# A change to a kernel

A Trainium2 kernel in raw Bass. Each change is traced through the code before it is run; then its result is given, and at the end why.

## The inputs

From the reference program:

~~~python
kernel_name = 'mk_flamingo_gated_d2_seqx_r8_aa52e5'
~~~

The reference program's inputs, by name, type and shape:

~~~text
x: float32 [32, 128, 128]
ctx_1024: float32 [32, 77, 128]
mask_BxSxS2_ik1: int32 [32, 128, 77]
mask_BxS2_bf0: bool [32, 77]
g_xattn: float32 [2]
g_ffn: float32 [2]
L0_xattn_Wq: float32 [128, 128]
L0_xattn_bq: float32 [128]
L0_xattn_Wk: float32 [128, 128]
L0_xattn_bk: float32 [128]
L0_xattn_Wv: float32 [128, 128]
L0_xattn_bv: float32 [128]
L0_xattn_ln_gamma: float32 [128]
L0_xattn_ln_beta: float32 [128]
L0_ffn_up: float32 [8, 256, 128]
L0_ffn_gate: float32 [8, 256, 128]
L0_ffn_down: float32 [8, 128, 256]
L0_ffn_router: float32 [8, 128]
L0_ffn_w_up_s: float32 [256, 128]
L0_ffn_w_gate_s: float32 [256, 128]
L0_ffn_w_down_s: float32 [128, 256]
L1_xattn_Wq: float32 [128, 128]
L1_xattn_bq: float32 [128]
L1_xattn_Wk: float32 [128, 128]
L1_xattn_bk: float32 [128]
L1_xattn_Wv: float32 [128, 128]
L1_xattn_bv: float32 [128]
L1_xattn_Wo: float32 [128, 128]
L1_xattn_bo: float32 [128]
L1_xattn_logit_scale: float32 [16]
L1_xattn_bias_table: float32 [257, 16]
L1_ffn_tile_sigs: float32 [8, 128]
L1_ffn_W: float32 [8, 128, 128]
L1_ffn_b: float32 [8, 128]
~~~

## The kernel

This version passes the check below. Parts that the changes do not touch are left out, as marked.

~~~python
from contextlib import ExitStack
import concourse.bass as bass
import numpy as np
from concourse import mybir
F32 = mybir.dt.float32
BF16 = mybir.dt.bfloat16
I32 = mybir.dt.int32
U32 = mybir.dt.uint32
U8 = mybir.dt.uint8
ALU = mybir.AluOpType
ACT = mybir.ActivationFunctionType
AX = mybir.AxisListType
# ... lines 13 to 15 left out
SK = 77
# ... lines 17 to 32 left out
PAIR = 2
NG = B // PAIR
QB = 8
NQ = B // QB
# ... lines 37 to 47 left out
ACT_SHARED = {("norm2", 0): (0, 4), ("xTs", 0): (4, 5), ("qs", 0): (5, 6), ("xTs", 1): (6, 7), ("pe0", 2): (7, 8)}
# ... lines 49 to 64 left out
C_FIRST = C_SEG + E * (QB + 1)
# ... lines 66 to 70 left out
def constants():
# ... lines 72 to 77 left out
    c[:, C_SEG:C_FIRST] = np.arange(E * (QB + 1)) % (QB + 1) != 0
# ... lines 79 to 99 left out
def wait(eng, sem, value):
    if isinstance(value, int) and value <= 0:
        return
    eng.wait_ge(sem, value)
# ... lines 104 to 118 left out
def written_out(n, stages):
    first = min(lag for _, lag in stages)
    for turn in range(n + max(lag for _, lag in stages) - first):
        for stage, lag in stages:
            item = turn - (lag - first)
            if 0 <= item < n:
                stage(item)
# ... lines 126 to 137 left out
def build(nc, a, out):
    with ExitStack() as ctx:
# ... lines 140 to 210 left out
        QH = [sb(f"QH{u}", [128, E, QB + 1]) for u in range(2)]
        upto = [sb(f"upto{u}", [128, E, QB + 1]) for u in range(2)]
# ... lines 213 to 224 left out
def everything(nc, sb, sem, sems, bank, a, out, m):
# ... lines 226 to 229 left out
    with nc.Block() as block:
# ... lines 231 to 241 left out
        def _(pe):
            h["pe_program"](pe)
            f["pe_program"](pe, h["s"]["wh"])
# ... lines 245 to 289 left out
def attend_0(nc, sb, sem, sems, bank, a, m, f, units):
# ... lines 291 to 308 left out
    xT = [halves(units["hT"][0][u], 0) for u in two]
    sm = [sb(f"sm{u}", [128, PAIR, SK]) for u in two]
# ... lines 311 to 324 left out
    best = sb("best", [128, QB])
    cand = sb("cand", [128, QB, E])
    where = sb("where", [128, E, QB])
    slotf = sb("slotf", [128, QB])
# ... lines 329 to 332 left out
    logit = bLG[:, 0:QB * E].rearrange("p (b e) -> p b e", b=QB)
    place = lambda q: (bLG if q == NQ - 1 else bMK if q == NQ - 2 else bSC)[:, 2 * S:2 * S + E * QB].rearrange("p (e b) -> p e b", e=E)
    s = sems("a", "w0 cen pe0 act0 stat var rs q xT xTs v v0 v1 mkr mk mb sc sm mx ex pT pTs u umv "
                  "iv inv z zg xmv inv1 xn1 xT2 xT2s lg sh cum rk wh slot")
# ... lines 337 to 341 left out
    spread = lambda t: t.rearrange("p (o d) -> p o d", o=1).to_broadcast([128, PAIR, D])
    late = [
        (m["padRi"][:, :], a["pad"].rearrange("(o n) -> o n", o=1).to_broadcast([128, B * SK])),
        (sorted_x[E * REGION:E * REGION + 512], a["spare"][E:E + 4].rearrange("t p d -> (t p) d")),
        (sorted_x[E * REGION + 512:E * REGION + DUMPS * 128], a["spare"][E:E + DUMPS - 4].rearrange("t p d -> (t p) d")),
        *[(m["wgu"][:, 2 * k:2 * k + 2, :], a["wgu"][:, 2 * k:2 * k + 2, :]) for k in range(E // 2)],
        *[(m["wdn"][:, 4 * k:4 * k + 4, :], a["wdn"][:, 4 * k:4 * k + 4, :]) for k in range(E // 4)],
        (m["w2"][:, :, :], a["w2"]), (m["b2"][:, :], a["b2"]),
    ]
    n_late = len(late)
    def sp_program(sp):
        def rows(k):
            sp.dma_start(X[:, PIECES[k]:PIECES[k + 1], :],
                         a["x"][PIECES[k]:PIECES[k + 1]].rearrange("b s d -> s b d")).then_inc(s_x[k], 16)
        def load(g):
            wait(sp, s["mkr"], g - 5)
            wait(sp, s["v"], g - 5)
            sp.dma_start(ctxT[g % 6][:, :], a["ctxT"][:, g, :]).then_inc(l_ctx[g % 6], 16)
            wait(sp, s["mb"], g - 2)
            sp.dma_start(mask[g % 3][:, :, :], a["mask"][:, pair(g), :]).then_inc(l_mask[g % 3], 16)
        rows(0)
        load(0)
        rows(1)
        load(1)
        rows(2)
        load(2)
        rows(3)
        load(3)
        rows(4)
        load(4)
        load(5)
        rows(5)
        load(6)
        sp.dma_start(m["wc"][:, :], a["wc"]).then_inc(m["s_wc"], 16)
        load(7)
        sp.dma_start(m["wide_qk"], bass.AP(tensor=a["table"].tensor, offset=128,
                                           ap=[[a["table"].shape[1], NH], [-1, 128], [1, SK]])).then_inc(m["s_window"], 16)
        for g in range(8, NG):
            load(g)
            sp.dma_start(*late[g - 8]).then_inc(s_late, 16)
        for dst, src in late[NG - 8:]:
            sp.dma_start(dst, src).then_inc(s_late, 16)
        sp.wait_ge(m["s_window"], 16)
        sp.dma_start(m["biasQ"][:, :, :], m["wide_qk"].rearrange("h q k -> q h k")).then_inc(m["s_bias"], 16)
    def pe_program(pe):
        pe.wait_ge(m["s_wa"], 16)
        nc.tensor.matmul(bMK[:, D + 1:D + 2], wkT, cols[:, 0:1], start=True, stop=True)
        pe.wait_ge(s["cen"], 2)
        nc.tensor.matmul(bMK[:, D + 2:D + 3], bv1B[:, :], cols[:, 1:2], start=True, stop=True)
        pe.wait_ge(s["cen"], 5)
        nc.tensor.matmul(bMK[:, 0:D], wkT, wqT, start=True, stop=True)
        nc.tensor.matmul(bMK[:, D:D + 1], wqT, cols[:, 1:2], start=True, stop=True).then_inc(s["pe0"], 1)
        pe.wait_ge(m["s_id"], 16)
        pe.wait_ge(s["act0"], 4)
        def rows_T(g):
            if g == 0 or piece_of(g) != piece_of(g - 1):
                pe.wait_ge(s_x[piece_of(g)], 16)
            wait(pe, s["xTs"], g)
            for b in range(PAIR):
                last = nc.tensor.transpose(bXT[:, b * 128:b * 128 + 128], X[:, PAIR * g + b, :], ident)
            last.then_inc(s["xT"], 1)
        def values(g):
            if g == 0:
                pe.wait_ge(m["s_wb"], 16)
            wait(pe, s["v1"], g)
            for b in range(PAIR):
                last = nc.tensor.matmul(bV[0:SK, b * 2 * D:(b + 1) * 2 * D], ctxT[g % 6][:, b * SK:(b + 1) * SK],
                                        wv01, start=True, stop=True)
            last.then_inc(s["v"], 1)
        def keys(g):
            pe.wait_ge(l_ctx[g % 6], 16 * (g // 6 + 1))
            wait(pe, s["mk"], g)
            nc.tensor.matmul(bMK[:, 0:PK], wqk[:, :], ctxT[g % 6][:, :], start=True, stop=True)
            if g == 0:
                pe.wait_ge(m["s_wb"], 16)
                pe.wait_ge(s["w0"], 2)
            nc.tensor.matmul(bMK[:, PK:2 * PK], wk1, ctxT[g % 6][:, :], start=True, stop=True)
            nc.tensor.matmul(BIAS, uqB[:, :], ctxT[g % 6][:, :], start=True, stop=False)
            pe.wait_ge(s["mb"], g + 1)
            nc.tensor.matmul(BIAS, identb[:, :], mb[g % 2][:, :, :].rearrange("p b k -> p (b k)"),
                             start=False, stop=True).then_inc(s["mkr"], 1)
        def scores(g):
            wait(pe, s["sm"], g)
            wait(pe, s["wh"], 2 * ((g - 11) // (QB // PAIR)) + 1)
            pe.wait_ge(s["xTs"], g + 1)
            pe.wait_ge(s["mk"], g + 1)
            for b in range(PAIR):
                last = nc.tensor.matmul(bSC[:, b * SK:(b + 1) * SK], xT[g % 2][:, b, :], M[g % 2][:, b * SK:(b + 1) * SK],
                                        start=True, stop=True)
            last.then_inc(s["sc"], 1)
        def probs_T(g):
            pe.wait_ge(s["ex"], g + 1)
            wait(pe, s["pTs"], g)
            for b in range(PAIR):
                last = nc.tensor.transpose(bPT[0:SK, b * 128:b * 128 + 128], P[g % 2][:, b, :], ident)
            last.then_inc(s["pT"], 1)
        def weigh(g):
            pe.wait_ge(s["pTs"], g + 1)
            pe.wait_ge(s["v0"], g + 1)
            wait(pe, s["z"], g - 1)
            for b in range(PAIR):
                last = nc.tensor.matmul(U[g % 2][:, b, :], PT[g % 2][:, b, :], V0[g % 2][:, b, :], start=True, stop=True)
            last.then_inc(s["u"], 1)
# ... lines 445 to 451 stand in the diff
        def ranked(q):
            pe.wait_ge(s["cum"], q + 1)
            nc.tensor.matmul(place(q), ones[:, :], upto[q % 2][:, :, 1:QB + 1], start=True, stop=False)
            nc.tensor.matmul(place(q), tri, QH[q % 2][:, :, 1:QB + 1], start=False, stop=True).then_inc(s["rk"], 1)
        def ranks(g):
            q, i = divmod(g, QB // PAIR)
            if i == QB // PAIR - 1 and q < NQ - 1:
                wait(pe, s["sm"], min(g + 7, NG))
                if q == NQ - 2:
                    pe.wait_ge(s["mk"], NG)
                ranked(q)
        def logits(g):
            q, i = divmod(g, QB // PAIR)
            pe.wait_ge(s["xT2s"], g + 1)
            for b in range(PAIR):
                last = nc.tensor.matmul(logit[:, PAIR * i + b, :], XNT[:, PAIR * g + b, :], router, start=True, stop=True)
            last.then_inc(s["lg"], 1)
        def unit(j):
            if j < EARLY:
                if j == 0:
                    pe.wait_ge(m["s_wc"], 16)
                    pe.wait_ge(s["sm"], NG)
                units["gate_up"](pe, j, 0)
                if j == 0:
                    pe.wait_ge(s["v1"], NG)
                units["gate_up"](pe, j, 1)
            if 0 < j <= EARLY:
                if j == 1:
                    pe.wait_ge(s["pTs"], NG)
                    pe.wait_ge(f["s_gate"], 1)
                units["down"](pe, j - 1)
        def warm(n):
            pe.wait_ge(s["v1"], NG)
            for k in range(n):
                nc.tensor.matmul(bV[:, 0:3 * PK], identb[:, :], mb[0][:, :, :].rearrange("p (o b) k -> p o (b k)", o=1)
                                 .to_broadcast([128, 3, PK]), start=True, stop=True)
        def before(table):
            def stage(g):
# ... lines 490 to 497 stand in the diff
        ranked(NQ - 1)
    def act_program(act):
        for dst, src, done in ((m["wa"][:, :], a["wa"], m["s_wa"]), (ident, a["cst"][:, C_IDENT:C_TRI], m["s_id"]),
                               (m["wb"][:, :], a["wb"], m["s_wb"]),
                               (m["rows"][:, :], a["rows"].rearrange("(o n) -> o n", o=1).to_broadcast([128, WR]), m["s_rows"]),
                               (cst[:, C_TRI:C_END], a["cst"][:, C_TRI:C_END], m["s_cst"])):
            act.dma_start(dst, src).then_inc(done, 16)
        act.wait_ge(s["pe0"], 1)
        nc.scalar.activation(uq[:, :], bMK[:, D + 1:D + 2], ACT.Copy).then_inc(s["act0"], 1)
        nc.scalar.activation(c0[:, :], bMK[:, D + 2:D + 3], ACT.Copy, scale=D ** -0.5).then_inc(s["act0"], 1)
        nc.scalar.activation(wqk[:, :], bMK[:, 0:D], ACT.Copy).then_inc(s["act0"], 1)
        nc.scalar.activation(m0[:, :], bMK[:, D:D + 1], ACT.Copy).then_inc(s["act0"], 1)
        act.wait_ge(m["s_rows"], 16)
        nc.scalar.activation(tg[:, :], gates, ACT.Tanh).then_inc(s["act0"], 1)
        nc.scalar.activation(qscale[:, :], cols[:, 4:5], ACT.Exp).then_inc(s["act0"], 1)
        def rows_T(g):
            act.wait_ge(s["xT"], g + 1)
            wait(act, s["sc"], g - 1)
            nc.scalar.activation(xT[g % 2][:, :, :].rearrange("p b s -> p (b s)"), bXT[:, 0:PAIR * S], ACT.Copy).then_inc(s["xTs"], 1)
        def keys(g):
            act.wait_ge(s["mkr"], g + 1)
            wait(act, s["sm"], g - 1)
            nc.scalar.activation(M[g % 2][:, :], bMK[:, 0:PK], ACT.Identity, bias=m0[:, 0:1])
            nc.scalar.activation(K1T[:, pair(g), :], bMK[:, PK:2 * PK].rearrange("p (b k) -> p b k", b=PAIR),
                                 ACT.Identity, bias=cols[:, 3:4])
            nc.scalar.activation(bias[g % 2][:, :, :].rearrange("p b k -> p (b k)"), BIAS, ACT.Identity,
                                 bias=c0[:, 0:1]).then_inc(s["mk"], 1)
        def values_1(g):
            act.wait_ge(s["v0"], g + 1)
            if g == 0:
                act.wait_ge(m["s_moved"], 1)
            src = bV[0:SK, :].rearrange("p (b l h d) -> p b l h d", b=PAIR, l=2, h=NH)
            for b in range(PAIR):
                last = nc.scalar.activation(V1[0:SK, :, PAIR * g + b, :], src[:, b, 1, :, :], ACT.Copy)
            last.then_inc(s["v1"], 1)
        def exps(g):
            act.wait_ge(s["mx"], g + 1)
            wait(act, s["pT"], g - 1)
            for b in range(PAIR):
                i = PAIR * g + b
                last = nc.scalar.activation(P[g % 2][:, b, :], sm[g % 2][:, b, :], ACT.Exp, bias=nmax[:, i:i + 1])
            last.then_inc(s["ex"], 1)
        def probs_T(g):
            act.wait_ge(s["pT"], g + 1)
            wait(act, s["u"], g - 1)
            nc.scalar.activation(PT[g % 2][:, :, :].rearrange("p b s -> p (b s)"), bPT[0:SK, 0:PAIR * S], ACT.Copy).then_inc(s["pTs"], 1)
        def norm1(g):
            act.wait_ge(s["inv1"], g + 1)
            for b in range(PAIR):
                last = nc.scalar.activation(XN[:, PAIR * g + b, 0:D], X[:, PAIR * g + b, :], ACT.Identity,
                                            bias=nb1[g % 2][:, b:b + 1], scale=r1[g % 2][:, b:b + 1])
# ... lines 549 to 562 stand in the diff
        dve.wait_ge(m["s_wa"], 16)
        dve.wait_ge(s["cen"], 1)
        nc.vector.tensor_scalar(bv1B[:, :], ones[:, :], cols[:, 0:1], None, ALU.mult).then_inc(s["cen"], 1)
        nc.vector.tensor_reduce(centre[:, :], wqT, AX.X, ALU.add).then_inc(s["cen"], 1)
        dve.wait_ge(s["cen"], 3)
        nc.vector.tensor_scalar(centre[:, :], centre[:, :], -1.0 / D, None, ALU.mult).then_inc(s["cen"], 1)
        dve.wait_ge(s["cen"], 4)
        nc.vector.tensor_scalar(wqT, wqT, centre[:, 0:1], None, ALU.add).then_inc(s["cen"], 1)
        step = [0]
        def count(ins):
            step[0] += 1
            ins.then_inc(s["stat"], 1)
        def then(ins):
            count(ins)
            dve.wait_ge(s["stat"], step[0])
        def stats(piece):
            dve.wait_ge(s_x[piece], 16)
            for b in range(PIECES[piece], PIECES[piece + 1]):
                last = nc.vector.bn_stats(stats0[:, b, :], X[:, b, :])
            last.then_inc(s["var"], 1)
        dve.wait_ge(s["act0"], 1)
        nc.vector.tensor_scalar(uqB[:, :], ones[:, :], uq[:, 0:1], D ** -0.5, ALU.mult, ALU.mult).then_inc(s["w0"], 1)
        dve.wait_ge(m["s_id"], 16)
        nc.vector.tensor_copy(identb[:, :], ident).then_inc(s["w0"], 1)
        def mask_bias(g):
            dve.wait_ge(l_mask[g % 3], 16 * (g // 3 + 1))
            wait(dve, s["mkr"], g - 1)
            nc.vector.tensor_scalar(mb[g % 2][:, :, :], mask[g % 3][:, :, :], 0.0, NEG, ALU.is_equal, ALU.mult).then_inc(s["mb"], 1)
            if g < 2:
                stats(g)
        def values_0(g):
            dve.wait_ge(s["v"], g + 1)
            wait(dve, s["u"], g - 1)
            if g == 0:
                dve.wait_ge(m["s_rows"], 16)
            src = bV[0:SK, :].rearrange("p (b l d) -> p b l d", b=PAIR, l=2)
            nc.vector.tensor_tensor(V0[g % 2][:, :, 0:D], src[:, :, 0, :],
                                    bv0[0:SK, :].rearrange("p (o d) -> p o d", o=1).to_broadcast([SK, PAIR, D]),
                                    ALU.add).then_inc(s["v0"], 1)
            if g == 0:
                dve.wait_ge(s["act0"], 5)
                for t in (gain, shift):
                    nc.vector.tensor_scalar(t, t, tg[:, 0:1], None, ALU.mult).then_inc(s["w0"], 1)
                dve.wait_ge(m["s_cst"], 16)
                nc.vector.tensor_copy(XN[:, :, D:D + 1], cst[:, C_ROW:C_OWN].rearrange("p (b o) -> p b o", o=1)).then_inc(s["w0"], 1)
                dve.wait_ge(s["w0"], 5)
        def shifted(g):
            dve.wait_ge(s["xT"], g + 1)
            x = X[:, pair(g), :]
            nc.vector.tensor_tensor(x, x, spread(shift), ALU.add).then_inc(s["sh"], 1)
        def masked(g):
            dve.wait_ge(s["sc"], g + 1)
            dve.wait_ge(s["rs"], piece_of(g) + 1)
            wait(dve, s["ex"], g - 1)
            for b in range(PAIR):
                i = PAIR * g + b
                last = nc.vector.scalar_tensor_tensor(out=sm[g % 2][:, b, :], in0=SCO[:, b, :], scalar=rstd0[:, i:i + 1],
                                                      in1=bias[g % 2][:, b, :], op0=ALU.mult, op1=ALU.add)
            last.then_inc(s["sm"], 1)
            dve.wait_ge(s["sm"], g + 1)
            nc.vector.tensor_reduce(nmax[:, pair(g)], sm[g % 2][:, :, :], AX.X, ALU.max, negate=True).then_inc(s["mx"], 1)
            if g + 2 < NG and piece_of(g + 2) != piece_of(g + 1):
                stats(piece_of(g + 2))
        def attend_stats(g):
            u = g % 2
            dve.wait_ge(s["u"], g + 1)
            wait(dve, s["inv"], g - 1)
            for b in range(PAIR):
                last = nc.vector.bn_stats(st[u][:, b, :], U[u][:, b, 0:D])
            count(last)
            nc.vector.tensor_scalar(es[u][:, :], U[u][:, :, D], EPS ** 0.5, None, ALU.mult)
            apart(dve, started)
            dve.wait_ge(s["stat"], step[0])
            for b in range(PAIR):
                last = nc.vector.bn_aggr(mv[u][:, b, :], st[u][:, b, :])
            last.then_inc(s["umv"], 1)
        def centred(g):
            u = g % 2
            dve.wait_ge(s["umv"], g + 1)
            wait(dve, s["zg"], g - 1)
            for b in range(PAIR):
                last = nc.vector.scalar_tensor_tensor(out=z[u][:, b, :], in0=U[u][:, b, 0:D], scalar=mv[u][:, b, 0:1],
                                                      in1=gain, op0=ALU.subtract, op1=ALU.mult)
            last.then_inc(s["z"], 1)
        def residual(g):
            u = g % 2
            dve.wait_ge(s["inv"], g + 1)
            dve.wait_ge(s["sh"], g + 1)
            dve.wait_ge(s["z"], g + 1)
            wait(dve, s["inv1"], g - 1)
            for b in range(PAIR):
                x = X[:, PAIR * g + b, :]
                last = nc.vector.scalar_tensor_tensor(out=x, in0=z[u][:, b, :], scalar=ru[u][:, b:b + 1], in1=x,
                                                      op0=ALU.mult, op1=ALU.add)
            last.then_inc(s["zg"], 1)
            apart(dve, started)
            dve.wait_ge(s["zg"], g + 1)
            for b in range(PAIR):
                last = nc.vector.bn_stats(st1[u][:, b, :], X[:, PAIR * g + b, :])
            count(last)
            apart(dve, started)
            dve.wait_ge(s["stat"], step[0])
            for b in range(PAIR):
                last = nc.vector.bn_aggr(mv1[u][:, b, :], st1[u][:, b, :])
            last.then_inc(s["xmv"], 1)
        def route(g):
            q, i = divmod(g, QB // PAIR)
            if i != QB // PAIR - 1:
                return
            own, flat = QH[q % 2], lambda t: t[:, :, :].rearrange("p e b -> p (e b)")
            over = lambda t: t.rearrange("p (b o) -> p b o", o=1).to_broadcast([128, QB, E])
            dve.wait_ge(s["lg"], g + 1)
            then(nc.vector.tensor_reduce(best[:, :], logit, AX.X, ALU.max))
            then(nc.vector.tensor_tensor(cand[:, :, :], logit, over(best[:, :]), ALU.is_equal))
            then(nc.vector.tensor_tensor(cand[:, :, :], cand[:, :, :],
                                         rankrow.rearrange("p (o e) -> p o e", o=1).to_broadcast([128, QB, E]), ALU.mult))
            then(nc.vector.tensor_reduce(best[:, :], cand[:, :, :], AX.X, ALU.max))
            if q == 0:
                nc.vector.tensor_copy(own[:, :, 0], firsts)
            else:
                nc.vector.tensor_copy(own[:, :, 0], upto[(q - 1) % 2][:, :, QB])
            then(nc.vector.tensor_tensor(own[:, :, 1:QB + 1].rearrange("p e b -> p b e"), cand[:, :, :], over(best[:, :]),
                                         ALU.is_equal))
            nc.vector.tensor_tensor_scan(flat(upto[q % 2]), segments, flat(own), 0.0, ALU.mult, ALU.add).then_inc(s["cum"], 1)
        def slots(g):
            q, i = divmod(g, QB // PAIR)
            if i != QB // PAIR - 1:
                return
            dve.wait_ge(s["rk"], q + 1)
            nc.vector.tensor_tensor(where[:, :, :], place(q), QH[q % 2][:, :, 1:QB + 1], ALU.mult).then_inc(s["wh"], 1)
            dve.wait_ge(s["wh"], 2 * q + 1)
            nc.vector.tensor_reduce(slotf[:, :], where[:, :, :].rearrange("p e b -> p b e"), AX.X, ALU.add).then_inc(s["wh"], 1)
            dve.wait_ge(s["wh"], 2 * q + 2)
            nc.vector.tensor_copy(slot[:, q * QB:(q + 1) * QB], slotf[:, :]).then_inc(s["slot"], 1)
        def unit(j):
            if j == 0:
                dve.wait_ge(m["s_wc"], 16)
                wds = m["wds"]
                nc.vector.tensor_scalar(wds, wds, tg[:, 2:3], None, ALU.mult).then_inc(f["s_gate"], 1)
            if j < EARLY:
                for k in range(HC):
# ... lines 704 to 710 stand in the diff
        nc.vector.tensor_tensor(qbias[:, :], cols[:, 2:3], qscale[:, :], ALU.mult)
    def scatter(pool, b):
        pool.wait_ge(s["slot"], b // QB + 1)
        nc.gpsimd.indirect_dma_start(sorted_x, bass.IndirectOffsetOnAxis(ap=slot[:, b:b + 1], axis=0),
                                     XN[:, b, :], None).then_inc(f["s_scat"], 16)
    def pool_program(pool):
        nc.gpsimd.memset(V1[:, :, :, :], 0.0).then_inc(m["s_moved"], 1)
        nc.gpsimd.memset(power[:, :], -0.5).then_inc(s["q"], 1)
        nc.gpsimd.memset(minus[:, :], -1.0).then_inc(s["q"], 1)
        nc.gpsimd.memset(m["epsD"][:, :], D * EPS).then_inc(s["q"], 1)
        nc.gpsimd.memset(m["quarter"][:, :], D / 4.0).then_inc(s["q"], 1)
        for u in two:
            nc.gpsimd.memset(V0[u][:, :, D:D + 1], 1.0)
        nc.gpsimd.memset(m["onesb"][:, :], 1.0 / 32)
        step = [0]
        def count(ins):
            step[0] += 1
            ins.then_inc(s["iv"], 1)
        def then(ins):
            count(ins)
            pool.wait_ge(s["iv"], step[0])
        def invert(piece):
            k = slice(PIECES[piece], PIECES[piece + 1])
            var, total, st0 = var0[:, k], sum0[:, k], stats0[:, k, :]
            wide = lambda t: m[t][:, 0:1].to_broadcast([128, PIECES[piece + 1] - PIECES[piece]])
            pool.wait_ge(s["var"], piece + 1)
            count(nc.gpsimd.tensor_tensor(var, st0[:, :, 1], st0[:, :, 4], ALU.subtract))
            then(nc.gpsimd.tensor_tensor(total, st0[:, :, 2], st0[:, :, 5], ALU.add))
            count(nc.gpsimd.tensor_tensor(var, var, var, ALU.mult))
            then(nc.gpsimd.tensor_tensor(total, total, wide("epsD"), ALU.add))
            then(nc.gpsimd.tensor_tensor(var, var, wide("quarter"), ALU.mult))
            then(nc.gpsimd.tensor_tensor(var, var, total, ALU.add))
            nc.gpsimd.tensor_tensor(rstd0[:, k], var, power[:, k], ALU.pow).then_inc(s["rs"], 1)
        pool.wait_ge(s["q"], 4)
        for k in range(4):
            invert(k)
        def inv_std0(g):
            u = g % 2
            pool.wait_ge(s["umv"], g + 1)
            wait(pool, s["zg"], g - 1)
            then(nc.gpsimd.tensor_tensor(vr[u][:, :], es[u][:, :], es[u][:, :], ALU.mult))
            then(nc.gpsimd.tensor_tensor(vr[u][:, :], vr[u][:, :], mv[u][:, :, 1], ALU.add))
            nc.gpsimd.tensor_tensor(ru[u][:, :], vr[u][:, :], power[:, 0:PAIR], ALU.pow).then_inc(s["inv"], 1)
            if g + 4 < NG and piece_of(g + 4) > 3 and piece_of(g + 4) != piece_of(g + 3):
                invert(piece_of(g + 4))
        def inv_std1(g):
            u = g % 2
            pool.wait_ge(s["xmv"], g + 1)
            wait(pool, s["xn1"], g - 1)
            count(nc.gpsimd.tensor_tensor(ve1[u][:, :], mv1[u][:, :, 1], eps[:, 0:1].to_broadcast([128, PAIR]), ALU.add))
            then(nc.gpsimd.tensor_tensor(nm1[u][:, :], mv1[u][:, :, 0], minus[:, 0:1].to_broadcast([128, PAIR]), ALU.mult))
            then(nc.gpsimd.tensor_tensor(r1[u][:, :], ve1[u][:, :], power[:, 0:PAIR], ALU.pow))
            nc.gpsimd.tensor_tensor(nb1[u][:, :], nm1[u][:, :], r1[u][:, :], ALU.mult).then_inc(s["inv1"], 1)
        def moved(g):
            if g >= QB // PAIR:
                scatter(pool, g - QB // PAIR)
        written_out(NG, [(inv_std0, 0), (inv_std1, 1), (moved, 4)])
    return locals()
def feed_forward_0(nc, sb, sem, sems, bank, a, m, units):
    X, XN, XNT, ones, ident, sgn, s_late = (m[k] for k in ("X", "XN", "XNT", "ones", "ident", "sgn", "s_late"))
    tilestart, bases, tile_experts, tile_rows, fill_rows = (m[k] for k in ("tilestart", "bases", "tile_experts", "tile_rows", "fill_rows"))
    sorted_x, routed, tg, bv1B, wo1, bo1 = (m[k] for k in ("sorted_x", "routed", "tg", "bv1B", "wo1", "bo1"))
    wgs, wus, wds, wgu, wdn, w2, b2 = (m[k] for k in ("wgs", "wus", "wds", "wgu", "wdn", "w2", "b2"))
    V1, VF, moves = m["V1"], m["VF"], m["moves"]
    padi = sb("padi", [1, E], I32)
    pad = sb("pad", [1, E])
    ends = sb("ends", [1, E])
    past = sb("past", [1, NTILE, E])
    skip = sb("skip", [1, NTILE])
    tef = sb("tef", [1, WORDS, PER_WORD])
    packed = sb("packed", [1, WORDS])
    two, WAYS = range(2), 4
    sg, hT, apart_s = units["sg"], units["hT"], units["s"]
    xs = [sb(f"xs{w}", [128, D + 1]) for w in range(WAYS)]
    to = sb("to", [128, NTILE], U32)
    xsT = [sb(f"xsT{u}", [128, 128]) for u in two]
    act_g = [sb(f"actg{u}", [128, H]) for u in two]
    hid = [sb(f"hid{u}", [128, H]) for u in two]
    hidT = [sb(f"hidT{u}", [128, HC, 128]) for u in two]
    ys = [sb(f"ys{w}", [128, D]) for w in range(WAYS)]
# ... lines 791 to 802 left out
    e = sems("e", "xT xTs h silu hid hT hTs y to ys")
# ... lines 804 to 807 left out
    def sp_program(sp, n_late):
# ... lines 809 to 816 left out
        for t in range(NTILE):
            row = sp.value_load(tile_rows[0:1, t:t + 1], min_val=0, max_val=E * REGION + (DUMPS - 1) * 128)
            wait(sp, e["xT"], t - WAYS + 1)
# ... lines 820 to 825 left out
    def pool_program(pool, scatter):
        for b in range(NG - QB // PAIR, B):
# ... lines 828 to 833 left out
    def pe_program(pe, s_wh):
# ... lines 835 to 862 left out
        def rows_T(t):
# ... lines 864 to 866 left out
            wait(pe, e["xTs"], t - 1)
            nc.tensor.transpose(bX[t % 2][:, 0:128], xs[t % WAYS][:, 0:D], ident).then_inc(e["xT"], 1)
# ... lines 869 to 876 left out
        def up(t):
            pe.wait_ge(e["xTs"], t + 1)
# ... lines 879 to 898 left out
        for t in range(-2, NTILE + 2):
            if 0 <= t < NTILE:
                up(t)
            if 0 <= t + 2 < NTILE:
                lookup(t + 2)
                rows_T(t + 2)
# ... lines 905 to 908 left out
    def act_program(act):
# ... lines 910 to 917 left out
        def rows_T(t):
            act.wait_ge(e["xT"], t + 1)
            wait(act, e["h"], t - 1)
            nc.scalar.activation(xsT[t % 2][:, :], bX[t % 2][:, 0:128], ACT.Copy).then_inc(e["xTs"], 1)
# ... lines 922 to 929 left out
        for t in range(-2, NTILE + 1):
            if 0 <= t < NTILE:
                silu(t)
            if 0 <= t + 2 < NTILE:
                rows_T(t + 2)
# ... lines 935 to 1017 left out
def attend_1(nc, sb, sem, sems, bank, out, m, f, units):
# ... lines 1019 to 1074 left out
    s = sems("d", "set clear x2 x2b st2 mv2 v2 nb2 xn2 xT xTs q qs kb vp sc sb mx su lo ex pT pTs pv os oT "
# ... lines 1076 to 1082 left out
    def pe_program(pe):
# ... lines 1084 to 1094 left out
        def norm_T(b, u):
            pe.wait_ge(s["xn2"], b + 1)
            wait(pe, s["qs"], b)
            nc.tensor.transpose(bA[:, 0:128], xn2[u][:, :], ident).then_inc(s["xT"], 1)
        def queries(b, u):
            pe.wait_ge(s["xTs"], b + 1)
            nc.tensor.matmul(bA[:, 0:128], wq1[:, :], xn2T[u][:, :], start=True, stop=True).then_inc(s["q"], 1)
        def scores(half):
# ... lines 1103 to 1116 left out
        def probs_T(n):
# ... lines 1118 to 1125 left out
        def weigh(n):
# ... lines 1127 to 1201 left out
        drain = {
            B + 2: [(signature, 5), (weigh(0), 3), (probs_T(2), 3), (weigh(1), 3), (probs_T(3), 3), (project, 4),
                    (choice_T, 5), (weigh(2), 3), (maps(0), 5), (weigh(3), 3), (maps(1), 5), (heads_T, 3),
# ... lines 1205 to 1209 left out
        pipeline(pe, B, [
            (signature, 5), (weigh(0), 3), (probs_T(2), 3), (weigh(1), 3), (probs_T(3), 3), (choice_T, 5),
            (project, 4), (weigh(2), 3), (maps(0), 5), (scores(1), 2), (weigh(3), 3), (maps(1), 5),
            (shared("queries"), 0), (queries, 1), (shared("T0"), 0), (probs_T(0), 2), (heads_T, 3),
            (picked_bias, 5), (shared("sc01"), 0), (scores(0), 1), (norm3_T, 4), (probs_T(1), 2),
            (mixed_T, 3), (shared("norm_T"), 0), (norm_T, 0)], drain=drain)
    def act_program(act):
# ... lines 1217 to 1222 left out
        def norm_T(b, u):
            act.wait_ge(s["xT"], b + 1)
            wait(act, s["q"], b - 1)
            nc.scalar.activation(xn2T[u][:, :], bA[:, 0:128], ACT.Copy).then_inc(s["xTs"], 1)
# ... lines 1227 to 1231 left out
        def exps(h):
# ... lines 1233 to 1238 left out
        def probs_T(n):
# ... lines 1240 to 1246 left out
        def norm2(b, u):
            act.wait_ge(s["nb2"], b + 1)
            wait(act, s["xT"], b - 1)
# ... lines 1250 to 1272 left out
        pipeline(act, B, [
            (shared("pe0"), 0), (probs_T(0), 2), (shared("norm2"), 0), (norm2, 0), (norm3_T, 4),
            (probs_T(1), 2), (mixed_T, 3), (shared("xTs"), 0), (norm_T, 0), (probs_T(2), 2), (choice_T, 4),
            (probs_T(3), 2), (exps(0), 1), (heads, 2), (shared("qs"), 0), (queries, 0), (norm3, 3)])
# ... lines 1277 to 1286 left out
    def dve_program(dve):
# ... lines 1288 to 1342 left out
        def residual(b, u):
# ... lines 1344 to 1386 left out
        drain = {B + 2: [(choose, 5), (residual, 4), (pick(0), 5), (mix, 3), (pick(1), 5), (add_bias, 5)],
                 B + 3: [(residual, 4), (choose, 5), (pick(0), 5)],
                 B + 4: [(choose, 5), (pick(1), 6), (add_bias, 6), (pick(0), 5), (pick(1), 5), (add_bias, 5)]}
        pipeline(dve, B, [
            (choose, 5), (shared("bias0"), 0), (bias(0), 2), (shared("max0"), 0), (maxima(0), 2),
            (residual, 4), (pick(0), 5), (shared("bias2"), 0), (bias(1), 2),
            (shared("stats2"), 0), (stats2, 0), (pick(1), 5), (shared("max1"), 0), (maxima(1), 2),
            (add_bias, 5), (shared("mix"), 0), (mix, 3), (shared("sub1"), 0), (subtract(1), 2)], drain=drain)
    def pool_program(pool):
# ... lines 1396 to 1398 left out
        def keys(b, u):
# ... lines 1400 to 1403 left out
        def values(b, u):
# ... lines 1405 to 1451 left out
        pipeline(pool, B, [
            (inv2, 1), (values, 2), (total, 6), (keys, 1), (with_bias, 2), (stream, 0), (inv3, 4)],
# ... lines 1454 to 1468 left out
def kernel(**inputs):
# ... lines 1470 to 1475 left out
    arrays = {
        "x": i("x"),
        "ctxT": i("ctx_1024").transpose(2, 0, 1).reshape(D, NG, PAIR * SK),
# ... lines 1479 to 1504 left out
~~~

## The check

Each version is built for the chip and then run in the instruction-level simulator with its race detector on. The run must end, and the outputs must be finite and agree with the reference within bounds. A version can fail by a data race, a semaphore race, a deadlock, NaN or inf, wrong values, a read of memory that it has not written, or a refusal by the build. The simulator fills memory that was never written with NaN and refuses most reads of bytes that still belong to an earlier tile. The race detector takes semaphore waits and drains, with what follows from them, as order. Queue order serves between TensorE's matmuls and transposes, except in the row-tile case below; on another engine it does not order a compute instruction's write after an earlier compute instruction's read, whatever the distance. It also counts as data races, when nothing orders them, two engines on one PSUM bank and 32-partition quadrant, reads included; two matmuls from different row tiles of one tiling mode into one bank and quadrant; and two Pool instructions in which different Q7 cores both read or both write the same 16 partitions, the cores being counted from each operand's start partition. A wait on an engine's compute instruction covers its earlier compute instructions. Most reads of SBUF or PSUM bytes last written under another tensor's name are refused, padding included.

## Change 1, to the kernel above

~~~diff
--- before.py
+++ after.py
@@ -445,7 +445,7 @@
         def norm1_T(g):
             pe.wait_ge(s["xn1"], g + 1)
             wait(pe, s["xT2s"], g)
-            pe.wait_ge(s["xTs"], min(g + 6, NG))
+            pe.wait_ge(s["xTs"], min(g + 7, NG))
             for b in range(PAIR):
                 last = nc.tensor.transpose(bT2[:, b * 128:b * 128 + 128], XN[:, PAIR * g + b, 0:D], ident)
             last.then_inc(s["xT2"], 1)
@@ -490,8 +490,8 @@
                 if g in table:
                     warm(table[g])
             return stage
-        written_out(NG, [(before({14: 7, 15: 3}), 7), (norm1_T, 7), (rows_T, 1), (values, 3), (weigh, 4), (before({15: 6}), 4),
-                         (keys, 0), (probs_T, 3), (ranks, 8), (scores, 1), (before({13: 2, 14: 2, 15: 2}), 7), (logits, 7), (unit, 18)])
+        written_out(NG, [(before({14: 7, 15: 3}), 8), (norm1_T, 8), (rows_T, 1), (values, 3), (weigh, 4), (before({15: 6}), 4),
+                         (keys, 0), (probs_T, 3), (ranks, 9), (scores, 1), (before({13: 2, 14: 2, 15: 2}), 8), (logits, 8), (unit, 18)])
         warm(8)
         pe.wait_ge(s["cum"], NQ)
         nc.tensor.matmul(bLG[:, 0:E], ones[:, :], upto[(NQ - 1) % 2][:, :, QB], start=True, stop=True).then_inc(f["s_count"], 1)
@@ -549,14 +549,14 @@
             last.then_inc(s["xn1"], 1)
         def norm1_T(g):
             act.wait_ge(s["xT2"], g + 1)
-            act.wait_ge(s["xT"], min(g + 7, NG))
+            act.wait_ge(s["xT"], min(g + 8, NG))
             nc.scalar.activation(XNT[:, pair(g), :], bT2[:, 0:PAIR * S].rearrange("p (b s) -> p b s", b=PAIR),
                                  ACT.Copy).then_inc(s["xT2s"], 1)
         def unit(j):
             if j < EARLY:
                 for k in range(HC):
                     units["silu"](act, j, k)
-        written_out(NG, [(unit, 19), (values_1, 3), (norm1, 6), (probs_T, 3), (keys, 0), (exps, 2), (rows_T, 0), (norm1_T, 6)])
+        written_out(NG, [(unit, 19), (values_1, 3), (norm1, 6), (probs_T, 3), (keys, 0), (exps, 2), (rows_T, 0), (norm1_T, 7)])
     def dve_program(dve):
         nc.vector.memset(ones[:, :], 1.0).then_inc(s["cen"], 1)
         nc.vector.memset(eps[:, :], EPS).then_inc(started, 1)
@@ -704,7 +704,7 @@
                     units["product"](dve, j, k)
             if 0 < j <= EARLY:
                 units["add"](dve, j - 1)
-        written_out(NG, [(route, 10), (values_0, 5), (attend_stats, 6), (shifted, 5), (centred, 6), (residual, 7), (masked, 3), (slots, 10), (mask_bias, 0), (unit, 20)])
+        written_out(NG, [(route, 11), (values_0, 5), (attend_stats, 6), (shifted, 5), (centred, 6), (residual, 7), (masked, 3), (slots, 11), (mask_bias, 0), (unit, 20)])
         dve.wait_ge(s["act0"], 6)
         nc.vector.tensor_scalar(qscale[:, :], qscale[:, :], 4.0, HD ** -0.5, ALU.min, ALU.mult).then_inc(s["cen"], 1)
         dve.wait_ge(s["cen"], 6)
~~~

### Trace

1. The hunks, in order.
   - PE `norm1_T`: wait on `xTs` goes from `min(g + 6, NG)` to `min(g + 7, NG)` (bT2).
   - PE `written_out`: `norm1_T`, `logits` and two `before` stages go from lag 7 to 8; `ranks` from 8 to 9 (bT2, bLG, `place(q)` in bSC/bMK).
   - ACT `norm1_T`: wait on `xT` goes to `min(g + 8, NG)`, lag 6 to 7.
   - DVE `written_out`: `route` and `slots` go from 10 to 11 (`lg`, `cum`, `rk`, `wh`, `slot`).

2. Turn rule: `item = turn - (lag - first)`, and each list has a stage of lag 0, so item = turn - lag. The keys 15 in `before` and `late[NG - 8:]` fit NG = 16, so NQ = 4 (the defining line is left out). `ranks` and `slots` act at g = 4q+3: 3, 7, 11, 15.

3. Transposes. Can PE `norm1_T(g)` starve? It is in PE turn g+8, before `rows_T(g+7)`. `xTs >= g+7` needs ACT `rows_T(g+6)`, fed by PE `rows_T(g+6)` in turn g+7. ACT `norm1_T(g)` waits for `xT >= g+8`, that is PE `rows_T(g+7)`, later in the same PE turn; nothing on PE between the two needs `xT2s`. For g = 0: `xTs >= 7`, then `xT >= 8`. At g = 15 both clamp to 16. This closes, and the raised counts also keep PE writes to bT2 away from ACT reads of earlier `rows_T` output.

4. Logits overwritten while `route` reads them? `logits(4)` is in PE turn 12, and `ranks(3)`, also in turn 12, comes earlier in the list with `pe.wait_ge(s["cum"], q + 1)`. `cum` = 1 comes from the scan that ends `route(3)`, after its reads of `logit`. Both lags moved together, so the order is kept.

5. bSC under `ranked(q)`. `wait(pe, s["sm"], min(g + 7, NG))` is unchanged, though at turn g+9 PE has already issued `scores(g+7)`. For g = 3: `sm >= 10`, while `scores(10)` went out in turn 11. Can DVE `masked(10)` still read bSC? `ranked(0)` also waits for `cum >= 1`, from `route(3)` in DVE turn 14; `masked(10)` is in DVE turn 13, earlier on that queue. A wait on an engine's compute instruction covers its earlier compute instructions, so the read is ordered. The Trainium skill's PSUM page makes any two engines on one bank and quadrant a collision; here `cum` prevents it.

6. Does `ranked(0)` get its `cum`? DVE must finish turn 13: `masked(10)` needs `sc >= 11`, PE turn 11; `attend_stats(7)` needs `u >= 8`, PE turn 11; `mask_bias(13)` needs `mkr >= 12`, PE `keys(11)` in turn 11. `route(3)` needs `lg >= 4`, PE `logits(3)` in turn 11. All precede PE's stop in turn 12, so `cum` arrives and `rk` becomes 1.

7. What stands next on PE? In turn 12 `scores(11)` follows `ranks(3)`. It executes `wait(pe, s["wh"], 2 * ((g - 11) // (QB // PAIR)) + 1)`: (11-11)//4 = 0, so `wh >= 1`. The helper skips only values <= 0, so this wait is real. For `scores(10)`, (-1)//4 = -1 gives -1, skipped.

8. Who raises `wh` to 1? The printed increments are in `slots`: the `where` multiply of `slots(3)`, in DVE turn 3+11 = 14. The DVE list order in turn 14 is `route(3)`, `values_0(9)`, `attend_stats(8)`, `shifted(9)`, `centred(8)`, `residual(7)`, `masked(11)`, then `slots(3)`. `masked(11)` begins with `dve.wait_ge(s["sc"], g + 1)`, that is `sc >= 12`, and the twelfth `sc` increment is the last matmul of `scores(11)`.

9. Could anything break that loop? PE stops at `scores(11)` for `wh >= 1`; DVE stops at `masked(11)` for `sc >= 12`, ahead of `slots(3)`. Each queue executes its waits in program order, and no other printed line increments `sc` or `wh`. Before the change `slots(3)` ran in DVE turn 13, after `masked(10)` and before `masked(11)`, so `wh` was raised in time. Lag 11 moves it behind `masked(11)`, while the constant 11 in `scores` stays.

10. Weighing: the transpose handshake, logit reuse and bSC order close. The cycle of steps 7 to 9 holds on every schedule, at q = 0, before any output. The race candidate of step 5 is ordered. The forecast is a hang in PE turn 12 and DVE turn 14.

Verdict before the run: it deadlocks (chance of passing: 3 in 100).

### Result

The version deadlocked.

~~~text
DeadlockException: Deadlock detected!
simulate(): machine quiescent with 5 timeline(s) still parked — deadlock:
  Core 0: DVE waits for PE, PE waits for DVE.
  Core 0: DVE is stuck at I-10306 (EventSemaphore, just before kernel.py:619): a_sc (Sem224) is 11 and must be >= 12. PE I-3216 (Matmult, kernel.py:429) would add 1, but comes 2 instructions after I-3214, where PE is stuck; 4 more instructions would add to it.
  Core 0: PE is stuck at I-3214 (EventSemaphore, just before kernel.py:429): a_wh (Sem245) is 0 and must be >= 1. DVE I-10312 (TensorTensor, kernel.py:692) would add 1, but comes 4 instructions after I-10306, where DVE is stuck; 7 more instructions would add to it.
  Core 0: PL is stuck at I-1223 (RegisterMove, just before kernel.py:714): a_slot (Sem246) is 0 and must be >= 1. DVE I-10316 (TensorCopy, kernel.py:696) would add 1, but comes 6 instructions after I-10306, where DVE is stuck; 3 more instructions would add to it.
  Core 0: ACT is stuck at I-7879 (EventSemaphore, just before kernel.py:516): a_xT (Sem216) is 12 and must be >= 13. PE I-3227 (Matmult, kernel.py:401) would add 1, but comes 9 instructions after I-3214, where PE is stuck; 3 more instructions would add to it.
  Core 0: SP is stuck at I-140 (TensorLoad, kernel.py:811): r_fill (Sem124) is 0 and must be >= 1. DVE I-10648 (TensorCopy, kernel.py:957) would add 1, but comes 228 instructions after I-10306, where DVE is stuck.
~~~

## Trying a fix

Steps 7 to 9 found it: PE I-3214 is `scores(11)` with a_wh 0, needing 1; DVE I-10306 is `masked(11)` with a_sc 11, needing 12. `slots(3)` must precede `masked(11)`. Reordering the stages, unlike relaxing `scores`, also keeps `sm` covering `slots(7)`.

~~~diff
--- before.py
+++ after.py
@@ -705,5 +705,5 @@
             if 0 < j <= EARLY:
                 units["add"](dve, j - 1)
-        written_out(NG, [(route, 11), (values_0, 5), (attend_stats, 6), (shifted, 5), (centred, 6), (residual, 7), (masked, 3), (slots, 11), (mask_bias, 0), (unit, 20)])
+        written_out(NG, [(route, 11), (values_0, 5), (attend_stats, 6), (shifted, 5), (centred, 6), (residual, 7), (slots, 11), (masked, 3), (mask_bias, 0), (unit, 20)])
         dve.wait_ge(s["act0"], 6)
         nc.vector.tensor_scalar(qscale[:, :], qscale[:, :], 4.0, HD ** -0.5, ALU.min, ALU.mult).then_inc(s["cen"], 1)
~~~

In DVE turn 14 `slots(3)` needs only `rk` from PE turn 12, issued before `scores(11)`, and raises `wh` before `masked(11)` waits. `slots(7)` and `scores(15)` close alike, and `sm` at NG again covers the last read of `place(1)`. Lag 11 and every wait stay. The new wait on `rk` ahead of `masked` closes in the printed order. The remaining risk is the left-out banks of the units beside the shifted `warm` calls. Chance of passing: 85 in 100.

The patched version passed the check.

The pass confirms that `slots` at lag 11 ahead of `masked` breaks the cycle; the patched version was not run on a chip. It cures the fault and keeps every lag and wait of the change. `scores(11)` still cannot overlap the `where` multiply, and `masked(11)` stands behind the wait on `rk` in `slots(3)`, as it did in the passing kernel.

## Why change 1 failed

The deciding rule comes from the code and the message: each queue meets its waits in program order. In the passing kernel `slots(3)` stood in DVE turn 13, after `masked(10)` and before `masked(11)`; that place in the queue protected the wait on `wh`. A chip would hang too (not run): the Trainium skill's page on debugging hangs lists unsatisfiable semaphore waits as a cause.

The trace in hindsight. Steps 7 to 9 decided it, and they hold. One detail of step 2 is wrong by the code: `ranks` does not act at g = 15, since it requires `q < NQ - 1`; the last group's `ranked(NQ - 1)` is called after the list. The verdict does not rest on it.

Step 2's sizes were inferred with the defining line left out. The message bears them out: `sc` 11, the one pending and "4 more" make 16 pairs; for `wh`, the one pending and "7 more" make 8 increments, two for each of 4 groups.

Step 3's closing remark on bT2 and `rows_T` rests on left-out bank bindings. Step 5's claim that `cum` orders the bSC read is sound by the code. The patched version, with `ranks` and its `sm` wait as the change left them, passed with the race detector on.

To carry over. When a stage's lag is raised in a software-pipelined schedule, recheck every wait whose threshold has a constant tied to the old lag, as the 11 in `scores` is to lag 10 of `slots` and lag 3 of `masked`, and the order of the stages that now share a turn. Then check that the instruction raising that semaphore does not stand behind a wait that only the waiting instruction, or one behind it on its queue, can satisfy.
